# Retimed step table of the cross-attention and MoE software pipeline (front-end projections, stacking, row maxima, gating and MLP phases)

A Trainium2 kernel in raw Bass, reviewed for correctness before it was run.

## The reference

~~~python
import numpy as np
import jax
import jax.numpy as jnp
def _softmax(x, axis=-1):
    return jax.nn.softmax(x, axis=axis)
def _gelu(x):
    return jax.nn.gelu(x, approximate=True)
def _silu(x):
    return jax.nn.silu(x)
def _sigmoid(x):
    return jax.nn.sigmoid(x)
def _layernorm(x, axis=-1, eps=1e-05):
    m = jnp.mean(x, axis=axis, keepdims=True)
    v = jnp.var(x, axis=axis, keepdims=True)
    return (x - m) / jnp.sqrt(v + eps)
def _scatter_add(tgt, idx, src, axis=0):
    return tgt.at[idx].add(src)
def _segment_sum(src, seg, n):
    return jax.ops.segment_sum(src, seg, n)
kernel_name = 'mk_xattn_ffn_d1_seqx_r4_939086'
def setup_inputs(seed: int=0):
    np.random.seed(seed)
    _w = jnp.asarray
    def _rec_inputs():
        import jax
        import jax.numpy as jnp
        _rk = jax.random.key(seed)
        x = -0.0002928 + 1 * jax.random.normal(jax.random.fold_in(_rk, 1), (16, 128, 256), jnp.float32)
        _lenS = 128 - jax.random.randint(jax.random.fold_in(_rk, 7), (16,), 0, max(1, 128 // 4) + 1, jnp.int32)
        _lenS2 = 128 - jax.random.randint(jax.random.fold_in(_rk, 8), (16,), 0, max(1, 128 // 4) + 1, jnp.int32)
        _ctx_1024P = jax.random.normal(jax.random.fold_in(_rk, 11), (16, 16, 256), jnp.float32)
        _ctx_1024c = jax.random.dirichlet(jax.random.fold_in(_rk, 511), 0.3 * jnp.ones((16,), jnp.float32), (16, 128))
        _ctx_1024t = jnp.einsum('bsk,bkd->bsd', _ctx_1024c, _ctx_1024P)
        _ctx_1024t = _ctx_1024t * jax.lax.rsqrt(jnp.mean(jnp.square(_ctx_1024t)) + 1e-12) * 0.953939
        ctx_1024 = -1.39393e-06 + 0.999914 * (_ctx_1024t + 0.3 * jax.random.normal(jax.random.fold_in(_rk, 611), (16, 128, 256), jnp.float32))
        return (x, ctx_1024)
    x, ctx_1024 = _rec_inputs()
    def _L0_xattn_setup():
        import jax, jax.numpy as jnp
        import numpy as np
        D_MODEL = 256
        N_HEAD = 16
        D_HEAD = D_MODEL // N_HEAD
        key = jax.random.key(seed)
        ks = jax.random.split(key, 6)
        B, L, M = (2, 512, 512)
        q = jax.random.normal(ks[0], (B, L, D_MODEL), dtype=jnp.float32)
        kv = jax.random.normal(ks[1], (B, L, D_MODEL), dtype=jnp.float32)
        mem = jax.random.normal(ks[2], (B, M, D_MODEL), dtype=jnp.float32)
        s = 1.0 / np.sqrt(D_MODEL)
        w_q = jax.random.normal(ks[3], (D_MODEL, D_MODEL), dtype=jnp.float32) * s
        w_kv = jax.random.normal(ks[4], (D_MODEL, 2 * D_HEAD), dtype=jnp.float32) * s
        w_concat = jax.random.normal(ks[5], (D_MODEL, D_MODEL), dtype=jnp.float32) * s
        return {'q': q, 'kv': kv, 'mem': mem, 'w_q': w_q, 'w_kv': w_kv, 'w_concat': w_concat}
    _L0_xattn_all = _L0_xattn_setup()
    _L0_xattn_in = {k: v for k, v in _L0_xattn_all.items() if k in ('w_q', 'w_kv', 'w_concat')}
    del _L0_xattn_all
    def _L0_ffn_setup():
        import math
        import jax, jax.numpy as jnp
        import numpy as np
        HIDDEN = 256
        INTER = 1024
        EXPERTS = 8
        B, T = (4, 512)
        EPS = 1e-12
        CAP_FACTOR = 1.0
        MIN_CAP = 4
        def layer_norm(x, g, b, eps=EPS):
            m = jnp.mean(x, axis=-1, keepdims=True)
            v = jnp.var(x, axis=-1, keepdims=True)
            return (x - m) * jax.lax.rsqrt(v + eps) * g + b
        def top1_gate(x, wg, capacity):
            logits = x @ wg
            gates = jax.nn.softmax(logits, axis=-1)
            E = wg.shape[-1]
            idx = jnp.argmax(gates, axis=-1)
            mask1 = jax.nn.one_hot(idx, E, dtype=gates.dtype)
            locations = jnp.cumsum(mask1, axis=0) - mask1
            mask1 = mask1 * (locations < capacity).astype(gates.dtype)
            gates1_s = jnp.sum(gates * mask1, axis=-1)
            loc_s = jnp.sum(locations * mask1, axis=-1).astype(jnp.int32)
            loc_oh = jax.nn.one_hot(loc_s, capacity, dtype=gates.dtype)
            combine = gates1_s[:, None, None] * mask1[:, :, None] * loc_oh[:, None, :]
            dispatch = jax.lax.stop_gradient((combine > 0).astype(x.dtype))
            return (combine, dispatch)
        key = jax.random.key(seed)
        ks = jax.random.split(key, 8)
        s = 0.02
        return {'x': jax.random.normal(ks[0], (B, T, HIDDEN), jnp.float32), 'attn_nw': jnp.ones((HIDDEN,), jnp.float32), 'attn_nb': jnp.zeros((HIDDEN,), jnp.float32), 'wg': jax.random.normal(ks[1], (HIDDEN, EXPERTS), jnp.float32) * s, 'inter_w': jax.random.normal(ks[2], (EXPERTS, HIDDEN, INTER), jnp.float32) * s, 'inter_b': jnp.zeros((EXPERTS, INTER), jnp.float32), 'output_w': jax.random.normal(ks[3], (EXPERTS, INTER, HIDDEN), jnp.float32) * s, 'output_b': jnp.zeros((EXPERTS, HIDDEN), jnp.float32), 'res_inter_w': jax.random.normal(ks[4], (HIDDEN, INTER), jnp.float32) * s, 'res_inter_b': jnp.zeros((INTER,), jnp.float32), 'res_output_w': jax.random.normal(ks[5], (INTER, HIDDEN), jnp.float32) * s, 'res_output_b': jnp.zeros((HIDDEN,), jnp.float32), 'res_coef': jax.random.normal(ks[6], (HIDDEN, 2), jnp.float32) * s}
    _L0_ffn_all = _L0_ffn_setup()
    _L0_ffn_in = {k: v for k, v in _L0_ffn_all.items() if k in ('attn_nw', 'attn_nb', 'wg', 'inter_w', 'inter_b', 'output_w', 'output_b', 'res_inter_w', 'res_inter_b', 'res_output_w', 'res_output_b', 'res_coef')}
    del _L0_ffn_all
    return {'x': x, 'ctx_1024': ctx_1024, 'L0_xattn_w_q': _L0_xattn_in['w_q'], 'L0_xattn_w_kv': _L0_xattn_in['w_kv'], 'L0_xattn_w_concat': _L0_xattn_in['w_concat'], 'L0_ffn_attn_nw': _L0_ffn_in['attn_nw'], 'L0_ffn_attn_nb': _L0_ffn_in['attn_nb'], 'L0_ffn_wg': _L0_ffn_in['wg'], 'L0_ffn_inter_w': _L0_ffn_in['inter_w'], 'L0_ffn_inter_b': _L0_ffn_in['inter_b'], 'L0_ffn_output_w': _L0_ffn_in['output_w'], 'L0_ffn_output_b': _L0_ffn_in['output_b'], 'L0_ffn_res_inter_w': _L0_ffn_in['res_inter_w'], 'L0_ffn_res_inter_b': _L0_ffn_in['res_inter_b'], 'L0_ffn_res_output_w': _L0_ffn_in['res_output_w'], 'L0_ffn_res_output_b': _L0_ffn_in['res_output_b'], 'L0_ffn_res_coef': _L0_ffn_in['res_coef']}
def reference(x, ctx_1024, L0_xattn_w_q, L0_xattn_w_kv, L0_xattn_w_concat, L0_ffn_attn_nw, L0_ffn_attn_nb, L0_ffn_wg, L0_ffn_inter_w, L0_ffn_inter_b, L0_ffn_output_w, L0_ffn_output_b, L0_ffn_res_inter_w, L0_ffn_res_inter_b, L0_ffn_res_output_w, L0_ffn_res_output_b, L0_ffn_res_coef):
    import jax
    import jax.numpy as jnp
    def _L0_xattn_ref(q, kv, mem, w_q, w_kv, w_concat):
        import jax, jax.numpy as jnp
        import numpy as np
        D_MODEL = 256
        N_HEAD = 16
        D_HEAD = D_MODEL // N_HEAD
        B, L, D = q.shape
        c = jnp.concatenate([mem, kv], axis=1)
        qh = (q @ w_q).reshape(B, L, N_HEAD, D_HEAD).transpose(0, 2, 1, 3)
        kvp = c @ w_kv
        k, v = (kvp[..., :D_HEAD], kvp[..., D_HEAD:])
        attn_score = jnp.einsum('bhid,bjd->bhij', qh, k) / np.sqrt(D_HEAD)
        attn_prob = jax.nn.softmax(attn_score, axis=-1)
        out = jnp.einsum('bhij,bjd->bhid', attn_prob, v)
        out = out.transpose(0, 2, 1, 3).reshape(B, L, D)
        return out @ w_concat
    def _L0_ffn_ref(x, attn_nw, attn_nb, wg, inter_w, inter_b, output_w, output_b, res_inter_w, res_inter_b, res_output_w, res_output_b, res_coef):
        import math
        import jax, jax.numpy as jnp
        import numpy as np
        HIDDEN = 256
        INTER = 1024
        EXPERTS = 8
        B, T = (4, 512)
        EPS = 1e-12
        CAP_FACTOR = 1.0
        MIN_CAP = 4
        def layer_norm(x, g, b, eps=EPS):
            m = jnp.mean(x, axis=-1, keepdims=True)
            v = jnp.var(x, axis=-1, keepdims=True)
            return (x - m) * jax.lax.rsqrt(v + eps) * g + b
        def top1_gate(x, wg, capacity):
            logits = x @ wg
            gates = jax.nn.softmax(logits, axis=-1)
            E = wg.shape[-1]
            idx = jnp.argmax(gates, axis=-1)
            mask1 = jax.nn.one_hot(idx, E, dtype=gates.dtype)
            locations = jnp.cumsum(mask1, axis=0) - mask1
            mask1 = mask1 * (locations < capacity).astype(gates.dtype)
            gates1_s = jnp.sum(gates * mask1, axis=-1)
            loc_s = jnp.sum(locations * mask1, axis=-1).astype(jnp.int32)
            loc_oh = jax.nn.one_hot(loc_s, capacity, dtype=gates.dtype)
            combine = gates1_s[:, None, None] * mask1[:, :, None] * loc_oh[:, None, :]
            dispatch = jax.lax.stop_gradient((combine > 0).astype(x.dtype))
            return (combine, dispatch)
        Bx, Tx, M = x.shape
        S = Bx * Tx
        E = wg.shape[-1]
        capacity = max(MIN_CAP, math.ceil(S / E * CAP_FACTOR))
        residual = x.reshape(S, M)
        attn_out = layer_norm(residual, attn_nw, attn_nb)
        combine, dispatch = top1_gate(attn_out, wg, capacity)
        dispatched = jnp.einsum('sec,sm->ecm', dispatch, attn_out)
        h = jax.nn.gelu(jnp.einsum('ecm,emi->eci', dispatched, inter_w) + inter_b[:, None, :], approximate=True)
        expert_out = jnp.einsum('eci,eim->ecm', h, output_w) + output_b[:, None, :]
        moe_out = jnp.einsum('sec,ecm->sm', combine, expert_out)
        rh = jax.nn.gelu(attn_out @ res_inter_w + res_inter_b, approximate=True)
        res_mlp_out = rh @ res_output_w + res_output_b
        coef = jax.nn.softmax(attn_out @ res_coef, axis=-1)
        out = res_mlp_out * coef[:, :1] + moe_out * coef[:, 1:]
        out = out + residual
        return out.reshape(Bx, Tx, M)
    x = x + _L0_xattn_ref(_layernorm(x, axis=-1), ctx_1024, ctx_1024, L0_xattn_w_q, L0_xattn_w_kv, L0_xattn_w_concat)
    x = x + _L0_ffn_ref(_layernorm(x, axis=-1), L0_ffn_attn_nw, L0_ffn_attn_nb, L0_ffn_wg, L0_ffn_inter_w, L0_ffn_inter_b, L0_ffn_output_w, L0_ffn_output_b, L0_ffn_res_inter_w, L0_ffn_res_inter_b, L0_ffn_res_output_w, L0_ffn_res_output_b, L0_ffn_res_coef)
    return x
_drawn_inputs = setup_inputs
def setup_inputs(seed=0):
    import zlib
    import numpy as np
    out = dict(_drawn_inputs(seed))
    spreads = {'L0_ffn_attn_nw': (1.0, 0.6),
     'L0_ffn_attn_nb': (0.0, 0.8),
     'L0_ffn_inter_b': (0.0, 0.8),
     'L0_ffn_output_b': (0.0, 0.8),
     'L0_ffn_res_inter_b': (0.0, 0.8),
     'L0_ffn_res_output_b': (0.0, 0.96)}
    factors = {'L0_ffn_wg': 8.0,
     'L0_ffn_inter_w': 8.0,
     'L0_ffn_output_w': 8.0,
     'L0_ffn_res_coef': 6.85,
     'L0_ffn_res_inter_w': 2.911}
    for name, (base, spread) in spreads.items():
        noise = np.random.default_rng([zlib.crc32(name.encode()), seed]).standard_normal(out[name].shape)
        drawn = base * np.exp(spread * noise) if base else spread * noise
        out[name] = jnp.asarray(drawn.astype(out[name].dtype))
    for name, factor in factors.items():
        out[name] = (out[name] * factor).astype(out[name].dtype)
    return out
~~~

## The kernel before

This version passed the check below.

Parts that the change does not touch are left out, as marked.

~~~python
import concourse.bass as bass
from concourse import mybir
from contextlib import ExitStack
def xattn_moe_ffn_kernel(nc, x, ctx, w_q, w_kv, w_c, nw, nb, wg, inter_w, inter_b, output_w, output_b,
                         res_inter_w, res_inter_b, res_output_w, res_output_b, res_coef, out):
    f32 = mybir.dt.float32
    bf16 = mybir.dt.bfloat16
    u32 = mybir.dt.uint32
    ALU = mybir.AluOpType
    ACT = mybir.ActivationFunctionType
    AX = mybir.AxisListType.X
    P = 128
    NBATCH, L, D = x.shape
    S = NBATCH * L
    DH = w_kv.shape[1] // 2
    NH = D // DH
    E, _, F = inter_w.shape
    KC = D // P
    FC = F // P
    T = 2
    UT = T * P
    U = S // UT
    CAP = -(-S // E)
    assert CAP == UT and L == P and KC == 2
    N = U + E
    REP = 6
    QPART = (0, 0, 0, 1, 1, 2)
    KPART = (0, 1, 2, 0, 1, 0)
    KS = REP * DH
    NG = E + 2
    G = 4 * T
    HG = NH // 4
    C2 = FC // 2
    NAO = 3
    NPS = 8
    SETS = 4
    SCALE = float(DH) ** -0.5
    ROW = D + 2
    R_RES, R_NW, R_NB = E * FC, E * FC + FC, E * FC + FC + KC
    NVEC = R_NB + KC
    x_v = x.rearrange("(u t) p d -> u p t d", t=T)
    ctx_v = ctx.rearrange("(u t) p d -> u p t d", t=T)
    out_v = out.rearrange("(b p) d -> b p d", p=P)
    dram_q = nc.dram_tensor("dram_q", [2, 3, D, UT], bf16).ap()
    disp = nc.dram_tensor("dispatched", [E * CAP + S, ROW], f32).ap()
    PERIOD = 32.0
    steps = []
    def add(time, *step):
        steps.append((time, len(steps), step))
    add(-200, "small")
    for u in range(U):
        own = PERIOD * u
        front = own - 2 * PERIOD if u != 1 else -30.0 - 24.0
        if u >= 1:
            add(front - PERIOD - 4, "load", u)
        add(front + 10, "ln1", u)
        add(front + 11, "xn", u)
        add(front + 24.1, "ctxT", u)
        add(front + 24.5, "xT", u)
        add(front + 25.0, "kv", u)
        add(front + 26.5, "q", u)
        add(front + 27.0, "vt", u)
        add(front + 27.2, "stack", u)
        for g, phase in enumerate((16.0, 16.1, 18.0, 18.1, 19.5, 21.0, 21.5, 22.0)):
            add(own - PERIOD + phase, "A", u, g)
        add(own - PERIOD + 24.0, "M", u)
        for g in range(G):
            add(own + 1.9 * g, "B", u, g)
            add(own + 1.9 * (g + 2) + 0.3, "PV", u, g)
        for b in range(T):
            add(own + 1.9 * (4 * b + 3 + 2) + 0.4, "o", u, b)
        add(own + 19.6, "oT", u)
        add(own + 20.8, "proj", u)
        add(own + 21.4, "ln2", u)
        add(own + 26.0, "core", u)
        add(own + 28.0, "gate", u)
        add(own + 30.0, "loc", u)
        add(own + PERIOD + 15.0 if u + 1 < U else own + 30.1, "gw", u)
        mlp = own + PERIOD
        for c, phase in enumerate((17.6, 19.0, 20.9, 22.5)):
            add(mlp + phase, "up", u, c)
        mlp += PERIOD
        for t in range(T):
            for q in range(4):
                add(mlp + 1.9 * (4 * t + q) + 0.6, "down", u, t, q)
    add(-180, "wload", -1)
    add(2 * PERIOD, "wload", 0)
    add(3 * PERIOD, "wload", 1)
    add(U * PERIOD + 0.1, "wload", 2)
    add(U * PERIOD + 0.2, "wload", 3)
    for e in range(E):
        own = (U + 1) * PERIOD + 16.0 * (e + 1)
        add((U + 1) * PERIOD + 8.3 if e == 0 else own - 8.0, "ein", e)
        for c, phase in enumerate((0.0, 4.0, 8.0, 12.0)):
            add(own + phase, "up", U + e, c)
        for t in range(T):
            for q in range(4):
                add(own + 16.0 + 1.0 + 8.0 * t + 0.1 * q, "down", U + e, t, q)
        if e + SETS < E:
            add(own + 16.0 + 12.5, "wload", e + SETS)
    add((U + E + 4) * PERIOD, "end")
    plan = [step for _, _, step in sorted(steps)]
    with ExitStack() as ex:
        def sb(name, shape, dt, stack=ex):
            return stack.enter_context(nc.sbuf_tensor(name, shape, dt))
        ident = sb("ident", [P, P], f32)
        tri = sb("tri", [P, P], bf16)
        ones = sb("ones", [P, P], bf16)
        past = sb("past", [P, NBATCH], f32)
        tokid = sb("tokid", [P, NBATCH], f32)
        desc = sb("desc", [P, T, E], f32)
        zrow = sb("zrow", [P, 2 * T, ROW], f32)
        mhalf = sb("mhalf", [P, T, 2], f32)
        vrow = sb("vrow", [NVEC, P], f32)
        vecT = sb("vecT", [P, NVEC], f32)
        resb = sb("resb", [P, D], f32)
        rbias = sb("rbias", [P, D], f32)
        xs = sb("xs", [P, NBATCH, D], f32)
        stats = sb("stats", [P, NBATCH, 6], f32)
        mv1 = sb("mv1", [P, NBATCH, 2], f32)
        va1 = sb("va1", [P, NBATCH], f32)
        rs1 = sb("rs1", [P, NBATCH], f32)
        mv2 = sb("mv2", [P, NBATCH, 2], f32)
        va2 = sb("va2", [P, NBATCH, 2], f32)
        yy = sb("yy", [P, NBATCH, 2], f32)
        oneplus = sb("oneplus", [P, NBATCH], f32)
        mrs = sb("mrs", [P, NBATCH], f32)
        coef0 = sb("coef0", [P, NBATCH], f32)
        slot = sb("slot", [P, NBATCH], u32)
        core = sb("core", [P, 2, T, ROW], f32)
        ao = sb("ao", [P, NAO, KC, UT], f32)
        h = sb("h", [P, 2, FC, UT], f32)
        yrow = sb("yrow", [P, 2, T, D], f32)
        ytmp = sb("ytmp", [P, T, D], f32)
        w1r = sb("w1r", [P, KC, F], f32)
        w2r = sb("w2r", [P, FC, D], f32)
        w1e = [sb(f"w1e{i}", [P, KC, F], f32) for i in range(2)]
        w2e = [sb(f"w2e{i}", [P, FC, D], f32) for i in range(2)]
        wg_raw = sb("wg_raw", [P, KC, NG], f32)
        gmax = sb("gmax", [P, T, 2], f32)
        gd = sb("gd", [P, 2, T, NG], f32)
        ge = sb("ge", [P, T, NG], f32)
        gkey = sb("gkey", [P, T, E], f32)
        gkm = sb("gkm", [P, T], f32)
        onehot = sb("onehot", [P, T, E], bf16)
        running = sb("running", [P, NBATCH + 1, E], bf16)
        gsum = sb("gsum", [P, T, 2], f32)
        grec = sb("grec", [P, T, 2], f32)
        gbase = sb("gbase", [P, T], f32)
        gloc = sb("gloc", [P, T, E], f32)
        gl = sb("gl", [P, T], f32)
        gkeep = sb("gkeep", [P, 2, T], f32)
        gs0 = sb("gs0", [P, T], f32)
        gs1 = sb("gs1", [P, T], f32)
        gw = sb("gw", [P, T], f32)
        att = ex.enter_context(ExitStack())
        ctxs = sb("ctxs", [P, 2, T, D], f32, att)
        xn = sb("xn", [P, T, D], f32, att)
        ctxT = sb("ctxT", [P, KC, UT], f32, att)
        xT = sb("xT", [P, KC, UT], f32, att)
        wq = sb("wq", [P, KC, D], f32, att)
        wkv = sb("wkv", [P, KC, 64], f32, att)
        wc = sb("wc", [P, KC, D], f32, att)
        qres = sb("qres", [P, KC, UT], f32, att)
        qpart = sb("qpart", [P, 3, KC, UT], bf16, att)
        kv32 = sb("kv32", [64, UT], f32, att)
        kres = sb("kres", [DH, UT], f32, att)
        kpart = sb("kpart", [DH, 3, UT], bf16, att)
        v32 = sb("v32", [P, 2, T, DH + 1], f32, att)
        qstack = sb("qstack", [KS + 2, 2, NH, UT], bf16, att)
        kstack = sb("kstack", [KS + 2, 2, UT], bf16, att)
        smax = sb("smax", [P, T * NH], f32, att)
        nmax = sb("nmax", [T * NH, 2, P], bf16, att)
        p32 = sb("p32", [P, NPS, 4, P], f32, att)
        o_rec = sb("o_rec", [P, T, NH], f32, att)
        o_rows = sb("o_rows", [P, T, D], f32, att)
        oT_s = sb("oT", [P, KC, UT], f32, att)
        att.close()
        w1e += [sb(f"w1e{i}", [P, KC, F], f32) for i in range(2, SETS)]
        w2e += [sb(f"w2e{i}", [P, FC, D], f32) for i in range(2, SETS)]
        drow = sb("drow", [P, E, T, ROW], f32)
        rowid = sb("rowid", [P, E, T], u32)
        outb = sb("outb", [P, E, D], f32)
        def weights(n):
            return (w1r, w2r) if n < U else (w1e[(n - U) % SETS], w2e[(n - U) % SETS])
        def two(a):
            return a[:, :].rearrange("p (k t) -> p k t", k=KC)
        mbank = [ex.enter_context(nc.psum_tensor(f"mbank{i}", [P, 512], f32)) for i in range(2)]
        sbank = [ex.enter_context(nc.psum_tensor(f"sbank{i}", [P, 512], f32)) for i in range(2)]
        ubank = [ex.enter_context(nc.psum_tensor(f"ubank{i}", [P, 2, UT], f32)) for i in range(2)]
        pbank = [ex.enter_context(nc.psum_tensor(f"pbank{i}", [P, NH, 32], f32)) for i in range(2)]
        sems = {}
        def sem(name):
            if name not in sems:
                sems[name] = ex.enter_context(nc.semaphore(name))
            return sems[name]
        RING = {"m": mbank, "s": sbank, "u": ubank, "p": pbank}
        FREED = {
            "vec": ("vec_ready", lambda: 1),
            "ctxT": ("ctx_copied", lambda u: u + 1), "xT": ("x_copied", lambda u: u + 1),
            "q": ("q_resid", lambda u: u + 1), "kv": ("kv_copied", lambda u: u + 1),
            "vt": ("v_ready", lambda u: u + 1), "M": ("m_split", lambda u: u + 1),
            "oT": ("oT_copied", lambda u: u + 1), "proj": ("x1_ready", lambda u: u + 1),
            "cT": ("ao_ready", lambda n: n + 1), "lg": ("gate_read", lambda u: u + 1),
            "loc": ("loc_read", lambda u: u + 1), "down": ("down_read", lambda n, t: T * n + t + 1),
            "A": ("a_read", lambda u, g: G * u + g + 1), "B": ("b_exp", lambda u, g: G * u + g + 1),
            "up": ("gelu_done", lambda n, c: 2 * (C2 * n + c + 1)),
            "PV": ("o_ready", lambda u, b: T * u + b + 1),
        }
        def uses(kind, *k):
            if kind == "small":
                return [("m", "vec")]
            if kind in ("ctxT", "xT", "q", "kv", "vt", "M", "oT", "proj", "loc"):
                return [("m", kind) + k]
            if kind == "core":
                return [("m", "cT") + k]
            if kind == "ein":
                return [("m", "cT", U + k[0])]
            if kind == "gate":
                return [("m", "lg") + k]
            if kind == "down":
                return [("m", "down") + k[:2]] if k[2] == 0 else []
            if kind in ("A", "B"):
                return [("s", kind) + k]
            if kind == "up":
                return [("u", "up") + k]
            if kind == "PV":
                return [("p", "PV", k[0], k[1] // HG)] if k[1] % HG == 0 else []
            return []
        place, before_it, held = {}, {}, {ring: [] for ring in RING}
        for step in plan:
            for ring, *key in uses(*step):
                key, line = tuple(key), held[ring]
                place[key] = RING[ring][len(line) % 2]
                before_it[key] = line[-2] if len(line) >= 2 else None
                line.append(key)
        block = ex.enter_context(nc.Block())
        @block.sync
        def _(sp):
            def small():
                sp.dma_start(xs[:, 0:T, :], x_v[0]).then_inc(sem("x_in0"), 16)
                sp.dma_start(ctxs[:, 0, :, :], ctx_v[0]).then_inc(sem("ctx_in0"), 16)
                sp.wait_ge(sem("wkv_zero"), 1)
                for part in range(2):
                    sp.dma_start(wkv[:, :, 32 * part:32 * part + DH],
                                 w_kv[:, part * DH:(part + 1) * DH].rearrange("(k p) n -> p k n", p=P))\
                      .then_inc(sem("wkv_in"), 16)
                sp.dma_start(wq[:, :, :], w_q.rearrange("(k p) n -> p k n", p=P)).then_inc(sem("wq_in"), 16)
                sp.dma_start(xs[:, T:2 * T, :], x_v[1]).then_inc(sem("x_in1"), 16)
                sp.dma_start(ctxs[:, 1, :, :], ctx_v[1]).then_inc(sem("ctx_in1"), 16)
                sp.dma_start(vrow[0:R_RES, :], inter_b.rearrange("e (c p) -> (e c) p", p=P)).then_inc(sem("vec_in"), 16)
                sp.dma_start(vrow[R_RES:R_NW, :], res_inter_b.rearrange("(c p) -> c p", p=P))\
                  .then_inc(sem("vec_in"), 16)
                sp.dma_start(vrow[R_NW:R_NB, :], nw.rearrange("(c p) -> c p", p=P)).then_inc(sem("vec_in"), 16)
                sp.dma_start(vrow[R_NB:NVEC, :], nb.rearrange("(c p) -> c p", p=P)).then_inc(sem("vec_in"), 16)
            def late():
                sp.dma_start(wc[:, :, :], w_c.rearrange("(k p) n -> p k n", p=P)).then_inc(sem("wc_in"), 16)
                sp.dma_start(wg_raw[:, :, 0:E], wg.rearrange("(k p) n -> p k n", p=P)).then_inc(sem("wg_in"), 16)
                sp.dma_start(wg_raw[:, :, E:NG], res_coef.rearrange("(k p) n -> p k n", p=P))\
                  .then_inc(sem("wg_in"), 16)
                sp.dma_start(resb[:, :], res_output_b.partition_broadcast(P)).then_inc(sem("resb_in"), 16)
                sp.wait_ge(sem("zrow_ready"), 3)
                for b in range(E // 2):
                    sp.dma_start(disp[b * 2 * CAP:(b + 1) * 2 * CAP, :].rearrange("(t p) d -> p t d", p=P),
                                 zrow[:, :, :]).then_inc(sem("disp_zero"), 16)
                sp.dma_start(out[S:S + 2 * CAP, :].rearrange("(t p) d -> p t d", p=P), zrow[:, :, 0:D])\
                  .then_inc(sem("acc_out"), 16)
            def load(u):
                if u == 1:
                    return
                sp.dma_start(xs[:, T * u:T * u + T, :], x_v[u]).then_inc(sem(f"x_in{u % 2}"), 16)
                sp.wait_ge(sem("ctxT_done"), u - 1)
                sp.dma_start(ctxs[:, u % 2, :, :], ctx_v[u]).then_inc(sem(f"ctx_in{u % 2}"), 16)
            def wload(e):
                if e < 0:
                    late()
                if e == 2:
                    sp.wait_ge(sem("x1_ready"), U)
                if e >= SETS:
                    sp.wait_ge(sem("down_done"), T * (U + e - SETS + 1))
                w1, w2 = weights(U + e if e >= 0 else 0)
                src1 = res_inter_w if e < 0 else inter_w[e]
                src2 = res_output_w if e < 0 else output_w[e]
                came = sem("wr_in" if e < 0 else f"we_in{e % SETS}")
                sp.dma_start(w1[:, :, :], src1.rearrange("(k p) f -> p k f", p=P)).then_inc(came, 16)
                sp.dma_start(w2[:, :, :], src2.rearrange("(c p) d -> p c d", p=P)).then_inc(came, 16)
            def stack(u):
                r = u % 2
                sp.wait_ge(sem("q_parts"), u + 1)
# ... lines 290 to 294 left out
                if u >= 2:
                    sp.wait_ge(sem("b_done"), G * (u - 1))
                for i, part in enumerate(KPART):
                    sp.dma_start(kstack[i * DH:(i + 1) * DH, r, :], kpart[:, part, :])\
                      .then_inc(sem(f"stack_in{r}"), 16)
                sp.wait_ge(sem("q_spill"), 16 * (u + 1))
                for i, part in enumerate(QPART):
                    sp.dma_start(qstack[i * DH:(i + 1) * DH, r, :, :],
                                 dram_q[r, part].rearrange("(h d) t -> d h t", d=DH))\
# ... lines 304 to 321 left out
            def end():
                sp.wait_ge(sem("acc_out"), 16 * (NBATCH + 1))
            calls = {"small": small, "load": load, "wload": wload, "stack": stack, "M": maxima, "ein": expert_in,
                     "down": down, "end": end}
            for step in plan:
# ... lines 327 to 329 left out
        def _(pool):
# ... lines 331 to 367 left out
            def k_parts(u):
# ... lines 369 to 374 left out
                pool.tensor_tensor(kpart[:, 2, :], kres[:, :], kpart[:, 1, :], ALU.subtract).then_inc(sem("k_parts"), 1)
            def ln2(u):
                c = slice(T * u, T * u + T)
                pool.wait_ge(sem("ln2_var"), u + 1)
                pool.tensor_tensor(yy[:, c, :], va2[:, c, :], mhalf[:, :, :], ALU.pow).then_inc(sem("ln2_pow"), 1)
            def residual(u):
                c = slice(T * u, T * u + T)
                pool.wait_ge(sem("ln2_pow"), u + 1)
                if u >= 2:
                    pool.wait_ge(sem(f"disp_in{u % 2}"), 16 * T * (u // 2))
                pool.tensor_copy(core[:, u % 2, :, D], tokid[:, c]).then_inc(sem("tokid_ready"), 1)
                pool.tensor_scalar(oneplus[:, c], yy[:, c, 0], 1.0, None, ALU.add)
                own(pool.tensor_tensor(mrs[:, c], yy[:, c, 0], mv2[:, c, 0], ALU.mult))
# ... lines 388 to 391 left out
            def combine(u):
# ... lines 393 to 397 left out
                for t in range(T):
                    i = T * u + t
                    pool.indirect_dma_start(out=disp[:, :], in_=core[:, u % 2, t, :], in_offset=None,
                                            out_offset=bass.IndirectOffsetOnAxis(ap=slot[:, i:i + 1], axis=0))\
                        .then_inc(sem(f"disp_in{u % 2}"), 16)
# ... lines 403 to 419 left out
            def end():
                for t in range(T):
                    pool.wait_ge(sem(f"y_out{t}"), 16 * E)
            calls = {"small": small, "ln1": ln1, "xn": norm_x, "kv": k_parts, "ln2": ln2, "core": residual,
                     "gw": combine, "down": down, "end": end}
            for step in plan:
                if step[0] in calls:
                    calls[step[0]](*step[1:])
        @block.tensor
        def _(pe):
# ... lines 430 to 452 left out
            def tr_ctx(u):
                pe.wait_ge(sem("ident_ready"), 1)
                pe.wait_ge(sem(f"ctx_in{u % 2}"), 16 * (u // 2 + 1))
                transposes(claim("ctxT", u), ctxs[:, u % 2, :, :], "ctxT_done")
            def tr_x(u):
                pe.wait_ge(sem("xn_ready"), u + 1)
                transposes(claim("xT", u), xn, "xT_done")
            def kv(u):
                if u == 0:
                    pe.wait_ge(sem("wkv_in"), 32)
                b = claim("kv", u)
                pe.wait_ge(sem("ctx_copied"), u + 1)
                product(b[0:64, 0:UT], chunks(wkv), chunks(ctxT)).then_inc(sem("kv_done"), 1)
            def q(u):
                if u == 0:
# ... lines 468 to 470 left out
                for m in range(KC):
                    last = product(b[:, m * UT:(m + 1) * UT], chunks(wq, slice(m * P, (m + 1) * P)), chunks(xT))
                last.then_inc(sem("q_done"), 1)
            def vt(u):
# ... lines 475 to 501 left out
            def weigh(u, g):
# ... lines 503 to 512 left out
                last.then_inc(sem("pv_done"), 1)
            def oT(u):
                b = claim("oT", u)
                pe.wait_ge(sem("o_ready"), T * (u + 1))
                transposes(b, o_rows, "oT_done")
            def proj(u):
                if u == 0:
                    pe.wait_ge(sem("wc_in"), 16)
                b = claim("proj", u)
                pe.wait_ge(sem("oT_copied"), u + 1)
                for t in range(T):
                    last = product(b[:, t * D:(t + 1) * D], chunks(oT_s, slice(t * P, (t + 1) * P)), chunks(wc))
                last.then_inc(sem("proj_done"), 1)
            def cT(u):
                b = claim("cT", u)
                pe.wait_ge(sem("core_ready"), u + 1)
                transposes(b, core[:, u % 2, :, 0:D], "cT_done")
            def lg(u):
                if u == 0:
# ... lines 532 to 537 left out
                last.then_inc(sem("lg_done"), 1)
            def loc(u):
                b = claim("loc", u)
                if u == 0:
                    pe.wait_ge(sem("route_const"), 5)
# ... lines 543 to 566 left out
            def down(n, t, q):
# ... lines 568 to 575 left out
                if q == 3:
                    last.then_inc(sem("down_done"), 1)
            calls = {"small": small, "ctxT": tr_ctx, "xT": tr_x, "kv": kv, "q": q, "vt": vt, "A": score_max,
                     "M": max_rows, "B": scores_T, "PV": weigh, "oT": oT, "proj": proj, "core": cT, "gate": lg,
                     "loc": loc, "ein": ein, "up": up, "down": down}
            for step in plan:
                if step[0] in calls:
                    calls[step[0]](*step[1:])
        @block.scalar
        def _(act):
            def copy(dst, src, scale=1.0):
                return nc.scalar.activation(dst, src, ACT.Copy, scale=scale)
            def ctx_copy(u):
                act.wait_ge(sem("ctxT_done"), u + 1)
                if u >= 1:
                    act.wait_ge(sem("kv_done"), u)
                copy(ctxT[:, :, :], two(place["ctxT", u])).then_inc(sem("ctx_copied"), 1)
            def x_copy(u):
                act.wait_ge(sem("xT_done"), u + 1)
                if u >= 1:
                    act.wait_ge(sem("q_done"), u)
                copy(xT[:, :, :], two(place["xT", u])).then_inc(sem("x_copied"), 1)
            def kv_copy(u):
                act.wait_ge(sem("kv_done"), u + 1)
                if u >= 1:
                    act.wait_ge(sem("k_parts"), u)
                    act.wait_ge(sem("v_done"), u)
                copy(kv32[:, :], place["kv", u][0:64, 0:UT]).then_inc(sem("kv_copied"), 1)
            def q_first(u):
                act.wait_ge(sem("q_done"), u + 1)
# ... lines 606 to 613 left out
            def scores_T(u, g):
# ... lines 615 to 618 left out
                nc.scalar.activation(p32[:, k % NPS, :, :], place["B", u, g][:, :].rearrange("p (h t) -> p h t", h=4),
                                     ACT.Exp, scale=SCALE).then_inc(sem("b_exp"), 1)
            def oT(u):
                act.wait_ge(sem("oT_done"), u + 1)
                if u >= 1:
                    act.wait_ge(sem("proj_done"), u)
                copy(oT_s[:, :, :], two(place["oT", u])).then_inc(sem("oT_copied"), 1)
            def affine(n):
                act.wait_ge(sem("cT_done"), n + 1)
# ... lines 628 to 642 left out
            def up(n, c):
# ... lines 644 to 647 left out
                for j in range(2):
                    f = 2 * c + j
                    col = (R_RES if n < U else (n - U) * FC) + f
                    nc.scalar.activation(h[:, n % 2, f, :], place["up", n, c][:, j, :], ACT.Gelu_apprx_tanh,
                                         bias=vecT[:, col:col + 1]).then_inc(sem("gelu_done"), 1)
            calls = {"ctxT": ctx_copy, "xT": x_copy, "kv": kv_copy, "q": q_first, "M": max_rows, "B": scores_T,
                     "oT": oT, "core": affine, "ein": lambda e: affine(U + e), "gw": gate_exp, "up": up}
            for step in plan:
                if step[0] in calls:
                    calls[step[0]](*step[1:])
        @block.vector
        def _(dve):
            V = nc.vector
# ... lines 661 to 713 left out
            def o(u, b):
# ... lines 715 to 719 left out
                V.tensor_tensor(o_rows[:, b, :].rearrange("p (h d) -> p h d", d=DH), bank[:, :, 0:DH],
                                o_rec[:, b, :].unsqueeze(2).broadcast_to([P, NH, DH]), ALU.mult)\
                    .then_inc(sem("o_ready"), 1)
            def proj(u):
                c = slice(T * u, T * u + T)
                dve.wait_ge(sem("proj_done"), u + 1)
                V.tensor_tensor(xs[:, c, :], xs[:, c, :], place["proj", u][:, :].rearrange("p (t d) -> p t d", t=T),
                                ALU.add).then_inc(sem("x1_ready"), 1)
            def ln2(u):
                c = slice(T * u, T * u + T)
                dve.wait_ge(sem("x1_ready"), u + 1)
# ... lines 731 to 734 left out
            def normed(u):
# ... lines 736 to 738 left out
                for t in range(T):
                    i = T * u + t
                    ins = V.tensor_scalar(core[:, u % 2, t, 0:D], xs[:, i, :], mv2[:, i, 0:1], yy[:, i, 1:2],
                                          ALU.subtract, ALU.mult)
                ins.then_inc(sem("core_ready"), 1)
            def gate(u):
                if u == 0:
                    dve.wait_ge(sem("route_const"), 5)
# ... lines 747 to 770 left out
            def place_rows(u):
                i = T * u
                dve.wait_ge(sem("onehot_ready"), u + 1)
                dve.wait_ge(sem("loc_done"), u + 1)
                b = place["loc", u][:, 0:T * E].rearrange("p (t e) -> p t e", t=T)
                V.tensor_tensor(gloc[:, :, :], b, onehot[:, :, :], ALU.mult).then_inc(sem("loc_read"), 1)
                dve.wait_ge(sem("loc_read"), u + 1)
# ... lines 778 to 782 left out
            def gate_weight(u):
# ... lines 784 to 788 left out
                own(V.tensor_tensor(coef0[:, i:i + T], ge[:, :, E], grec[:, :, 1], ALU.mult))
                n = own(V.tensor_tensor(gw[:, :], ge[:, :, E + 1], grec[:, :, 1], ALU.mult))
                V.tensor_tensor(gs0[:, :], grec[:, :, 0], gkeep[:, u % 2, :], ALU.mult).then_inc(sem("ge_read"), 1)
                after(n)
                dve.wait_ge(sem("ge_read"), u + 1)
                V.tensor_tensor(core[:, u % 2, :, D + 1], gw[:, :], gs0[:, :], ALU.mult).then_inc(sem("slot_ready"), 1)
            def rowids(e):
                dve.wait_ge(sem(f"drow_in{e}"), 16)
                V.tensor_copy(rowid[:, e, :], drow[:, e, :, D]).then_inc(sem("rowid_ready"), 1)
            def down(n, t, q):
# ... lines 799 to 802 left out
                if n < U:
                    i = T * n + t
                    dve.wait_ge(sem("xs_ready"), i + 1)
                    V.scalar_tensor_tensor(out=xs[:, i, :], in0=b, scalar=coef0[:, i:i + 1], in1=xs[:, i, :],
                                           op0=ALU.mult, op1=ALU.add).then_inc(sem("down_read"), 1)
                else:
                    e = n - U
                    if t == 0:
# ... lines 811 to 817 left out
            calls = {"small": small, "ln1": ln1, "q": q_rest, "vt": vt, "A": score_max, "M": max_rows, "o": o,
                     "proj": proj, "ln2": ln2, "core": normed, "gate": gate, "loc": place_rows, "gw": gate_weight,
                     "ein": rowids, "down": down}
            for step in plan:
                if step[0] in calls:
                    calls[step[0]](*step[1:])
_INS = ['x', 'ctx_1024', 'L0_xattn_w_q', 'L0_xattn_w_kv', 'L0_xattn_w_concat', 'L0_ffn_attn_nw', 'L0_ffn_attn_nb',
        'L0_ffn_wg', 'L0_ffn_inter_w', 'L0_ffn_inter_b', 'L0_ffn_output_w', 'L0_ffn_output_b', 'L0_ffn_res_inter_w',
        'L0_ffn_res_inter_b', 'L0_ffn_res_output_w', 'L0_ffn_res_output_b', 'L0_ffn_res_coef']
def kernel(**inputs):
# ... lines 828 to 833 left out
    for name in _INS:
        a = _np.ascontiguousarray(inputs[name])
        arrays[f"in_{name}"] = a
        args.append(nc.dram_tensor(f"in_{name}", a.shape, _mybir.dt.from_np(a.dtype), kind="ExternalInput").ap())
    nb, l, d = inputs['x'].shape
    args.append(nc.dram_tensor("out_rows", (nb * l + 512, d), _mybir.dt.float32, kind="ExternalOutput").ap())
# ... lines 840 to 843 left out
~~~

## The change

Every engine walks one sorted list of timed steps, and the same list decides the order in which PSUM banks are handed out. The change moves phases inside the 32-unit period. The context and query projections of the unit after next, and this unit's output projection and second layer norm, start earlier. The row maxima, the stacking DMAs, the location matmul and the last up-projection chunk move later, so that the in-order queues stall less. No arithmetic, buffer or semaphore is altered.

~~~diff
--- before.py
+++ after.py
@@ -54,31 +54,31 @@
         if u >= 1:
             add(front - PERIOD - 4, "load", u)
         add(front + 10, "ln1", u)
         add(front + 11, "xn", u)
-        add(front + 24.1, "ctxT", u)
-        add(front + 24.5, "xT", u)
-        add(front + 25.0, "kv", u)
-        add(front + 26.5, "q", u)
+        add(front + 23.0, "ctxT", u)
+        add(front + 23.4, "xT", u)
+        add(front + 23.8, "kv", u)
+        add(front + 24.8, "q", u)
         add(front + 27.0, "vt", u)
-        add(front + 27.2, "stack", u)
-        for g, phase in enumerate((16.0, 16.1, 18.0, 18.1, 19.5, 21.0, 21.5, 22.0)):
+        add(front + 28.5, "stack", u)
+        for g, phase in enumerate((16.0, 16.1, 18.0, 18.1, 19.8, 21.0, 21.5, 22.0)):
             add(own - PERIOD + phase, "A", u, g)
-        add(own - PERIOD + 24.0, "M", u)
+        add(own - PERIOD + 26.1, "M", u)
         for g in range(G):
             add(own + 1.9 * g, "B", u, g)
             add(own + 1.9 * (g + 2) + 0.3, "PV", u, g)
         for b in range(T):
             add(own + 1.9 * (4 * b + 3 + 2) + 0.4, "o", u, b)
-        add(own + 19.6, "oT", u)
-        add(own + 20.8, "proj", u)
-        add(own + 21.4, "ln2", u)
-        add(own + 26.0, "core", u)
-        add(own + 28.0, "gate", u)
-        add(own + 30.0, "loc", u)
-        add(own + PERIOD + 15.0 if u + 1 < U else own + 30.1, "gw", u)
+        add(own + 19.0, "oT", u)
+        add(own + 20.0, "proj", u)
+        add(own + 20.4, "ln2", u)
+        add(own + 25.0, "core", u)
+        add(own + 27.0, "gate", u)
+        add(own + 31.0, "loc", u)
+        add(own + PERIOD + 15.0 if u + 1 < U else own + 31.1, "gw", u)
         mlp = own + PERIOD
-        for c, phase in enumerate((17.6, 19.0, 20.9, 22.5)):
+        for c, phase in enumerate((17.6, 19.1, 20.9, 27.1)):
             add(mlp + phase, "up", u, c)
         mlp += PERIOD
         for t in range(T):
             for q in range(4):
~~~

## The check

The check is the build for the chip, then a run in the instruction-level simulator with its race detector on. The run must end, and the outputs must be finite and agree with the reference within bounds. The ways it can end:

A. it passes
B. a data race: two accesses to the same memory (SBUF, PSUM or DRAM) that nothing orders, a PSUM bank conflict among them
C. a semaphore race: a wait that different increments can meet, or an increment or clear that is not ordered with a wait and can change what the wait sees
D. deadlock or hang: instructions wait on each other for ever, whether the build finds the cycle, the simulator stops, or the run times out
E. NaN or inf turns up in an output or on the way
F. wrong values: finite, but they differ from the reference by more than the check allows
G. a read of memory that was never written or still holds another tile's data, or an access out of bounds
H. the build refuses the kernel: no space, an operand or instruction that the hardware rules do not allow, or a check of the builder such as low-precision accumulation
I. the chip stops the program with an error

## The review, before the run

Only `add(...)` times change, so the risks are per-engine program order, the PSUM ring order and any ordering that the old sequence supplied implicitly. U = 8. In period k the engines handle unit k's attention, k+1's `A`/`M`, k+2's front, k-1's `up` and k-2's `down`.

**PSUM ring m.** The new steady order is down t0, down t1, oT, proj, ctxT, xT, kv, q, cT, M, lg, vt, loc. Each claim waits for the one two places earlier.
- ctxT waits for `oT_copied`, xT for `x1_ready`, kv for `ctx_copied`, and q for `x_copied`.
- cT waits for `kv_copied`, M for `q_resid`, lg for `ao_ready`, vt for `m_split`, and loc for `gate_read`.
- Each release comes from a step that stands earlier in the list, so no cycle appears.
- `gate` u and `vt` u+2 tie at 27.0. Insertion order puts gate first on every engine.

**Rings s, u and p.** The order of A, B, up and PV among themselves is kept. `up` chunk 3 at 27.1 still precedes its `down` in the next period. `h` (two deep) and `ao` (three deep) keep their distance.

**ACT and DVE order.** `q` now precedes `core` on both. `q_first` needs the earlier spill, which belongs to the previous period's `stack`. It does not need this unit's `core`, so this is safe.

**Pool order.** ln2, kv, core are in the same order as before.

**Tail.** `loc` 255, `gw` 255.1 and `wload` 2 at 256.1 keep their order. The aliased weight buffers still wait for `x1_ready` U.

**SP order.** This is the doubtful place. `stack` moved from front+27.2 to front+28.5, while `load` u stays at `front - PERIOD - 4`. In steady state `load(k+4)` is at 28.0, so it now runs before `stack(k+2)`; it used to run after.

The x DMA in `load` is issued before any wait of its own: `sp.dma_start(xs[:, T * u:T * u + T, :], x_v[u]).then_inc(sem(f"x_in{u % 2}"), 16)`. Units u and u+2 share that semaphore. The earlier unit's wait for its x, or a wait of SP's own for that x, must therefore be ordered before this issue.

- Old order: `stack(u-2)` came first on SP. Its `sp.wait_ge(sem("q_parts"), u + 1)` implies that ln1 of the same unit had already consumed its load.
- New order, u = 4 to 7: `M` (26.1) still precedes `load` on SP. The maxima depend on DVE's `A` steps (16 to 22), which follow `ln1` (10) in DVE order. These loads are covered.
- u = 3: `load` at -4 follows `stack(1)` at -25.5. Covered.
- u = 2: `load` is at 0 - 36 = -36. `stack(0)` was at -64 + 27.2 = -36.8 and is now at -35.5. `M(0)` is only at -5.9.

Before `load(2)`, the visible SP waits are `wkv_zero` and `zrow_ready`, both about constants. Nothing makes SP wait until ln1(0) has passed its `x_in0` wait for 16.

Two DMAs on `x_in0`, for xs rows 0:2 and 4:6, can then be outstanding together. The first threshold of 16 can be met by a mixture of their increments. The Trainium skill, "DMA: Bandwidth & Descriptors", says a DMA's sixteen increments arrive separately and that two DMAs in flight on one semaphore can satisfy a wait early. Being on the same queue does not order completion.

The context half is safe: `sp.wait_ge(sem("ctxT_done"), u - 1)` stands before its DMA.

**Data hazards.** Every unit has its own xs rows, so the early load overwrites nothing. The hazard is the wait's meaning. In practice the first DMA probably lands first, so values would probably be right. A detector of ordering would still object.

**Numerics, shapes and uninitialised reads.** All expressions are unchanged. `v32`, `kpart`, `qpart` and `dram_q` keep their order, since the waits that guard them are unchanged.

The least trusted place is `load(2)` against `stack(0)` on SP in the prologue.

Chances: A 20, B 6, C 66, D 5, E 0.5, F 1, G 1, H 0.3, I 0.2.

Forecast: C.

## The result

The version failed with a semaphore race.

~~~text
SemaphoreRace: SP (I-76) increments semaphore 100:x_in0 from 16 to 32 and is not ordered after DVE (I-3460)'s wait for it >= 16, which can be met by SP (I-52) (incremented it to 16) and also by this update: on hardware the wait may pass after either.
~~~

## The repair

A later version passed the same check. Against the failing version:

~~~diff
--- before.py
+++ after.py
@@ -262,18 +262,19 @@
                 sp.wait_ge(sem("zrow_ready"), 3)
                 for b in range(E // 2):
                     sp.dma_start(disp[b * 2 * CAP:(b + 1) * 2 * CAP, :].rearrange("(t p) d -> p t d", p=P),
                                  zrow[:, :, :]).then_inc(sem("disp_zero"), 16)
                 sp.dma_start(out[S:S + 2 * CAP, :].rearrange("(t p) d -> p t d", p=P), zrow[:, :, 0:D])\
                   .then_inc(sem("acc_out"), 16)
             def load(u):
                 if u == 1:
                     return
+                sp.wait_ge(sem("ln1_var"), u - 1)
                 sp.dma_start(xs[:, T * u:T * u + T, :], x_v[u]).then_inc(sem(f"x_in{u % 2}"), 16)
                 sp.wait_ge(sem("ctxT_done"), u - 1)
                 sp.dma_start(ctxs[:, u % 2, :, :], ctx_v[u]).then_inc(sem(f"ctx_in{u % 2}"), 16)
             def wload(e):
                 if e < 0:
                     late()
                 if e == 2:
                     sp.wait_ge(sem("x1_ready"), U)
                 if e >= SETS:
~~~

## Why

The fault is an order on the SP queue that used to come for free and was lost. The changed line is `add(front + 28.5, "stack", u)`, formerly at `front + 27.2`. The line it now falls behind did not move: `add(front - PERIOD - 4, "load", u)`.

Unit 0 has `front` = -64 and unit 2 has `front` = 0. `load(2)` therefore stands at 0 - 32 - 4 = -36. `stack(0)` stood at -36.8, just before it. After the change it stands at -35.5, just after it.

That mattered because of `sp.wait_ge(sem("q_parts"), u + 1)` in `stack`. Unit 0's query parts come from its projection, which needs its normalised x and so its first load. With `stack(0)` first, SP could not issue `load(2)` until unit 0 had consumed its x.

With `stack(0)` second, the SP list before `load(2)` holds only `small` and `wload(-1)`, since `load(1)` returns at once. Their only waits are `wkv_zero` and `zrow_ready`, and neither concerns the consumption of x.

The instruction numbers agree. Take I-52 as the first DMA of `small`, and number waits as well as DMAs. `small` then runs from 52 to 63. `late` runs from 64 to 73, counting its four `disp_zero` DMAs and the store to `out`. The two weight DMAs are 74 and 75. The next instruction is `load(2)`'s x DMA, I-76, so nothing of `stack(0)` lies between.

`load(0)` is never planned, so I-76 is the second increment of `x_in0`, from 16 to 32, as the message says. The DVE wait for at least 16 belongs by its threshold to unit 0. Its line, presumably in DVE's `ln1`, is left out above. While that wait is still pending, both DMAs can be in flight and sixteen counts may be a mixture of the two. The wait then no longer means that unit 0's rows have landed.

The repair is one line, `sp.wait_ge(sem("ln1_var"), u - 1)`, placed before the x DMA in `load`. For u = 2 it demands one count. If `ln1_var` rises once per unit, the count u - 1 covers units 0 to u - 2, and u - 2 is exactly the previous user of `x_in{u % 2}`. The second DMA is then issued only after the first unit's wait has passed, so 16 can again mean only the first DMA. This is a cure and not a way round the check: it restores the missing order explicitly and keeps the new times. The diff has no other line.

The existing `sp.wait_ge(sem("ctxT_done"), u - 1)` could not help, because it comes after the x DMA and guards only the context half.

Some things stay open. The increment of `ln1_var` is in lines left out, so that it rises once per unit, after that unit's wait for its x, is read from the name and the passing run. The one message shown does not tell whether loads 3 to 7 were ordered. By the step times `load(3)` still follows `stack(1)` (-4 against -25.5). For u = 4 to 7, `load(u)` follows `M(u-3)` on SP, and that step's maxima follow `ln1(u-2)` in DVE order. Moving `stack` back to `front + 27.2` would probably also remove this report (not run).

## On a chip

It could do harm: the Trainium skill's DMA page states that two DMAs in flight on one semaphore can let a wait pass before the first has fully landed, and unit 0's layer norm would then work from rows of `xs` that have not all arrived. By the code it is unlikely here, because the weight and zero-fill DMAs stand between the two loads on the same queue and one engine would have to run ahead of another by that whole backlog; no chip run is shown.

## The review in hindsight

The forecast was right, and for the right cause. The deciding step was to look beyond the reordered compute phases to the SP queue and put numbers on the pair that changed places in the prologue: `load(2)` at -36 against `stack(0)` moved from -36.8 to -35.5. The review then asked which SP wait still stood between the two increments of `x_in0`, and found only waits about constants.

It also separated unit 2 from units 3 to 7 by naming what still covers each, and noticed that the `ctxT_done` wait protects only the context DMA. There is no real flaw. The absolute instruction numbers could not be known without the message, but the count from `small` to `load(2)` matches the reported I-76.

## What to carry to other kernels

When only the times or the order of steps change, list for each queue the pairs that changed places, the prologue included, and ask which wait the moved step used to supply to those behind it. For each semaphore shared by alternate loads, check that the issue of the next DMA is ordered after the earlier consumer's wait or after the earlier DMA's completion, by a wait that stands before the DMA and not after it. The order of two DMAs on one queue is no substitute, since their increments arrive piece by piece. An order that matters is better stated as its own wait than left to a neighbour's position.
